# A change to a kernel

A Trainium2 kernel in Tile. Each change is traced through the code before it is run; then its result is given, and at the end why.

## The reference

~~~python
import numpy as np
import jax
import jax.numpy as jnp
def _softmax(x, axis=-1):
    return jax.nn.softmax(x, axis=axis)
def _gelu(x):
    return jax.nn.gelu(x, approximate=True)
def _silu(x):
    return jax.nn.silu(x)
def _sigmoid(x):
    return jax.nn.sigmoid(x)
def _layernorm(x, axis=-1, eps=1e-5):
    m = jnp.mean(x, axis=axis, keepdims=True)
    v = jnp.var(x, axis=axis, keepdims=True)
    return (x - m) / jnp.sqrt(v + eps)
def _scatter_add(tgt, idx, src, axis=0):
    return tgt.at[idx].add(src)
def _segment_sum(src, seg, n):
    return jax.ops.segment_sum(src, seg, n)
kernel_name = 'mk_adj_preln_d2_adj_256_894209'
def setup_inputs(seed: int = 0):
    np.random.seed(seed)
    _w = jnp.asarray
    def _rec_inputs():
        import jax
        import jax.numpy as jnp
        _gk = jax.random.key(seed)
        x = -0.0002928 + 1 * jax.random.normal(jax.random.fold_in(_gk, 1), (16, 1024, 256), jnp.float32)
        _a = jax.random.bernoulli(jax.random.fold_in(_gk, 2), 0.03125, (16, 1024, 1024))
        _a = jnp.logical_or(_a, jnp.eye(1024, dtype=bool))
        adj = _a.astype(jnp.int32)
        return x, adj
    x, adj = _rec_inputs()
    def _L0_gnn_setup():
        import jax, jax.numpy as jnp
        import numpy as np
        B, N, DIN, DOUT, H = (8, 2048, 256, 256, 8)
        HD = DOUT // H
        SCALE = HD ** (-0.5)
        key = jax.random.key(seed)
        ks = jax.random.split(key, 10)
        x = jax.random.normal(ks[0], (B, N, DIN), dtype=jnp.float32)
        adj = jax.random.randint(ks[1], (B, N, N), 0, 2, dtype=jnp.int32)
        eye = jnp.eye(N, dtype=jnp.int32)
        adj = jnp.maximum(adj, eye[None])
        s_in = (2.0 / DIN) ** 0.5
        s_out = (2.0 / DOUT) ** 0.5
        Wq = jax.random.normal(ks[2], (DOUT, DIN), dtype=jnp.float32) * s_in
        Wk = jax.random.normal(ks[3], (DOUT, DIN), dtype=jnp.float32) * s_in
        Wv = jax.random.normal(ks[4], (DOUT, DIN), dtype=jnp.float32) * s_in
        Wo = jax.random.normal(ks[5], (DOUT, DOUT), dtype=jnp.float32) * s_out
        bq = jnp.zeros((DOUT,), jnp.float32)
        bk = jnp.zeros((DOUT,), jnp.float32)
        bv = jnp.zeros((DOUT,), jnp.float32)
        bo = jnp.zeros((DOUT,), jnp.float32)
        return {'x': x, 'adj': adj, 'Wq': Wq, 'bq': bq, 'Wk': Wk, 'bk': bk, 'Wv': Wv, 'bv': bv, 'Wo': Wo, 'bo': bo}
    _L0_gnn_all = _L0_gnn_setup()
    _L0_gnn_in = {k: v for k, v in _L0_gnn_all.items() if k in ('Wq', 'bq', 'Wk', 'bk', 'Wv', 'bv', 'Wo', 'bo', )}
    del _L0_gnn_all
    def _L1_gnn_setup():
        import jax, jax.numpy as jnp
        import numpy as np
        LEAKY_SLOPE = 0.2
        NEG_INF = -9000000000000000.0
        def _edge_scores(h, a_k):
            e = jnp.einsum('bid,bjd->bij', h * a_k[:, 0], h)
            return jax.nn.leaky_relu(e, negative_slope=LEAKY_SLOPE)
        key = jax.random.key(seed)
        k1, k2, k3, k4, k5, k6 = jax.random.split(key, 6)
        B, N, D = (32, 512, 256)
        hidden = jax.random.normal(k1, (B, N, D), dtype=jnp.float32)
        adj = jax.random.randint(k2, (B, N, N), 0, 5, dtype=jnp.int32)
        a_0 = jax.random.normal(k3, (D, 1), dtype=jnp.float32)
        a_1 = jax.random.normal(k4, (D, 1), dtype=jnp.float32)
        a_2 = jax.random.normal(k5, (D, 1), dtype=jnp.float32)
        a_3 = jax.random.normal(k6, (D, 1), dtype=jnp.float32)
        return {'hidden': hidden, 'adj': adj, 'a_0': a_0, 'a_1': a_1, 'a_2': a_2, 'a_3': a_3}
    _L1_gnn_all = _L1_gnn_setup()
    _L1_gnn_in = {k: v for k, v in _L1_gnn_all.items() if k in ('a_0', 'a_1', 'a_2', 'a_3', )}
    del _L1_gnn_all
    return {
        "x": x,
        "adj": adj,
        "L0_gnn_Wq": _L0_gnn_in["Wq"],
        "L0_gnn_bq": _L0_gnn_in["bq"],
        "L0_gnn_Wk": _L0_gnn_in["Wk"],
        "L0_gnn_bk": _L0_gnn_in["bk"],
        "L0_gnn_Wv": _L0_gnn_in["Wv"],
        "L0_gnn_bv": _L0_gnn_in["bv"],
        "L0_gnn_Wo": _L0_gnn_in["Wo"],
        "L0_gnn_bo": _L0_gnn_in["bo"],
        "L1_gnn_a_0": _L1_gnn_in["a_0"],
        "L1_gnn_a_1": _L1_gnn_in["a_1"],
        "L1_gnn_a_2": _L1_gnn_in["a_2"],
        "L1_gnn_a_3": _L1_gnn_in["a_3"],
    }
def reference(x, adj, L0_gnn_Wq, L0_gnn_bq, L0_gnn_Wk, L0_gnn_bk, L0_gnn_Wv, L0_gnn_bv, L0_gnn_Wo, L0_gnn_bo, L1_gnn_a_0, L1_gnn_a_1, L1_gnn_a_2, L1_gnn_a_3):
    import jax
    import jax.numpy as jnp
    def _L0_gnn_ref(x, adj, Wq, bq, Wk, bk, Wv, bv, Wo, bo):
        import jax, jax.numpy as jnp
        import numpy as np
        B, N, DIN, DOUT, H = (8, 2048, 256, 256, 8)
        HD = DOUT // H
        SCALE = HD ** (-0.5)
        b, n, _ = x.shape
        def proj(W, bias):
            y = jnp.einsum('bnf,of->bno', x, W) + bias
            return y.reshape(b, n, H, HD).transpose(0, 2, 1, 3)
        Q, K, V = (proj(Wq, bq), proj(Wk, bk), proj(Wv, bv))
        scores = jnp.einsum('bhnd,bhmd->bhnm', Q, K) * SCALE
        mask = adj[:, None, :, :] == 0
        scores = jnp.where(mask, -jnp.inf, scores)
        attn = jax.nn.softmax(scores, axis=-1)
        attn = jnp.nan_to_num(attn, nan=0.0)
        out = jnp.einsum('bhnm,bhmd->bhnd', attn, V)
        out = out.transpose(0, 2, 1, 3).reshape(b, n, DOUT)
        return jnp.einsum('bno,po->bnp', out, Wo) + bo
    def _L1_gnn_ref(hidden, adj, a_0, a_1, a_2, a_3):
        import jax, jax.numpy as jnp
        import numpy as np
        LEAKY_SLOPE = 0.2
        NEG_INF = -9000000000000000.0
        def _edge_scores(h, a_k):
            e = jnp.einsum('bid,bjd->bij', h * a_k[:, 0], h)
            return jax.nn.leaky_relu(e, negative_slope=LEAKY_SLOPE)
        h = hidden
        e_0 = _edge_scores(h, a_0)
        e_1 = _edge_scores(h, a_1)
        e_2 = _edge_scores(h, a_2)
        e_3 = _edge_scores(h, a_3)
        scores = jnp.where(adj == 1, e_0, NEG_INF)
        scores = jnp.where(adj == 2, e_1, scores)
        scores = jnp.where(adj == 3, e_2, scores)
        scores = jnp.where(adj == 4, e_3, scores)
        alpha = jax.nn.softmax(scores, axis=-1)
        return jnp.einsum('bij,bjd->bid', alpha, h)
    h = jnp.maximum(_layernorm(x, axis=-1), 0.0)
    x = x + _L0_gnn_ref(h, adj, L0_gnn_Wq, L0_gnn_bq, L0_gnn_Wk, L0_gnn_bk, L0_gnn_Wv, L0_gnn_bv, L0_gnn_Wo, L0_gnn_bo)
    h = jnp.maximum(_layernorm(x, axis=-1), 0.0)
    x = x + _L1_gnn_ref(h, adj, L1_gnn_a_0, L1_gnn_a_1, L1_gnn_a_2, L1_gnn_a_3)
    return x
_drawn_inputs = setup_inputs
def setup_inputs(seed=0):
    import zlib
    import numpy as np
    out = dict(_drawn_inputs(seed))
    spreads = {'L0_gnn_bq': (0.0, 0.362),
     'L0_gnn_bk': (0.0, 0.8),
     'L0_gnn_bv': (0.0, 0.1),
     'L0_gnn_bo': (0.0, 0.1)}
    factors = {}
    for name, (base, spread) in spreads.items():
        noise = np.random.default_rng([zlib.crc32(name.encode()), seed]).standard_normal(out[name].shape)
        drawn = base * np.exp(spread * noise) if base else spread * noise
        out[name] = jnp.asarray(drawn.astype(out[name].dtype))
    for name, factor in factors.items():
        out[name] = (out[name] * factor).astype(out[name].dtype)
    return out
~~~

## The kernel

This version passes the check below. Parts that the changes do not touch are left out, as marked.

~~~python
from contextlib import ExitStack
import concourse.bass as bass
import concourse.tile as tile
from concourse import mybir
from concourse.masks import make_identity
from concourse._compat import with_exitstack
F32 = mybir.dt.float32
F32R = mybir.dt.float32r
BF16 = mybir.dt.bfloat16
I32 = mybir.dt.int32
U16 = mybir.dt.uint16
AF = mybir.ActivationFunctionType
ALU = mybir.AluOpType
AX = mybir.AxisListType
P = 128
HEADS = 8
HD = 32
GROUP = 4
N_KINDS = 4
EPS = 1e-5
# ... lines 21 to 27 stand in the diff
def by_chunk(place):
    return place.rearrange("p (c n) -> p c n", n=P)
@with_exitstack
def gnn_kernel(
    ctx: ExitStack,
# ... lines 33 to 35 left out
    wq: bass.AP,
    bq: bass.AP,
    wk: bass.AP,
# ... lines 39 to 48 left out
):
    nc = tc.nc
    B, N, D = x.shape
    NT = N // P
    NC = D // P
    SCALE = HD ** (-0.5)
    HALF = 512
    NB = P // HD
    LAG = NT + 1
    LEAD = NT + 1
    KEY_STEPS = (6, 9, 10, 13, 16, 20, 22, 24)
    KEPT = LAG + 1
    const = ctx.enter_context(tc.tile_pool(name="const", bufs=1))
    graph = ctx.enter_context(tc.tile_pool(name="graph", bufs=2))
    keys = ctx.enter_context(tc.tile_pool(name="keys", bufs=1))
    work = ctx.enter_context(tc.tile_pool(name="work", bufs=2))
    ptp = ctx.enter_context(tc.tile_pool(name="ptp", bufs=7))
    dram = ctx.enter_context(tc.tile_pool(name="dram", bufs=2, space=bass.MemoryType.DRAM))
    small = ctx.enter_context(tc.tile_pool(name="small", bufs=4))
    ps_s = ctx.enter_context(tc.tile_pool(name="ps_s", bufs=1, space=bass.MemoryType.PSUM))
    ps_tr = ctx.enter_context(tc.tile_pool(name="ps_tr", bufs=2, space=bass.MemoryType.PSUM))
    ps_acc = ctx.enter_context(tc.tile_pool(name="ps_acc", bufs=2, space=bass.MemoryType.PSUM))
    banks = [ps_acc.tile([P, 2, D], F32, tag=f"acc{i}", name=f"acc{i}", bufs=1) for i in range(2)]
    sums_place, brief, early, late = (banks[i // 2][:, i % 2, :] for i in range(4))
    sides = [ps_s.tile([P, N], F32, tag=f"s{i}", name=f"s{i}") for i in range(2)]
# ... lines 74 to 81 left out
    bo_t = const.tile([P, D], F32, name="bo_t")
    def load_biases():
# ... lines 84 to 88 left out
        for i in range(2):
            nc.sync.dma_start(
                out=bv_t[:, i * P : (i + 1) * P].rearrange("p (r d) -> p r d", r=2),
                in_=bv.rearrange("(r i d) -> i r d", i=2, r=2)[i].partition_broadcast(P),
            )
# ... lines 94 to 103 stand in the diff
        for fc in range(NC):
            for oc in range(NC):
                nc.tensor.transpose(tr[:, fc * NC + oc, :], rows[:, oc, fc * P : (fc + 1) * P], ident)
        if name == "wvT":
            for fc in range(NC):
                nc.vector.tensor_copy(
                    wt[:, fc].rearrange("p (i r d) -> p r i d", i=2, r=2),
# ... lines 111 to 117 stand in the diff
        n = mv.shape[1]
        def place(name, dtype=F32):
            if n <= 4:
                return small.tile([P, 4], dtype, tag=name, name=name)[:, :n]
            places.append(name)
            return many[:, len(places) * n - n : len(places) * n].bitcast(dtype)
        places = []
        if n > 4:
            many = work.tile([P, D], F32, tag="wide", name="many", bufs=1)
        ve = place("ve")
        g.tensor_scalar(ve, mv[:, :, 1], EPS, None, ALU.add)
        r = place("r")
        g.tensor_tensor(r, ve, less_half.to_broadcast([P, n]), ALU.pow)
        shift = place("shift")
        g.tensor_tensor(shift, mv[:, :, 0], r, ALU.mult)
        g.tensor_scalar(shift, shift, -1.0, None, ALU.mult)
        return r, shift
    def stats_place(n):
        if n > 4:
            return work.tile([P, n, nc.vector.BN_AGGR_DIM], F32, tag="h0", name="mv", bufs=1)
        return small.tile([P, 4, nc.vector.BN_AGGR_DIM], F32, tag="mv", name="mv")[:, :n, :]
    def stats_of(xt, mv):
        st = small.tile([P, nc.vector.BN_STATS_DIM], F32, tag="bnst")
        nc.vector.bn_stats(out=st, in_=xt)
        nc.vector.bn_aggr(out=mv, in_=st)
    qds, kds, vs, keysets, weights = {}, {}, {}, {}, {}
    class Piece:
        def __init__(self, b, first, n=1):
# ... lines 146 to 152 stand in the diff
                return ptp.tile(shape, dtype, tag=tag, name=tag)
            bufs = {"p": 4, "blocks": 3, "halves": 2 if self.n == 1 else 4, "qt": 2, "xin": 2}.get(tag, 1)
            return work.tile(shape, dtype, tag=tag, name=tag, bufs=bufs)
        def load(self, queue=nc.gpsimd):
            self.x = self.buffer(0, [P, self.n, D])
# ... lines 158 to 160 left out
        def stats(self):
            mv = stats_place(self.n)
            for t in range(self.n):
                stats_of(self.x[:, t, :], mv[:, t, :])
            self.norm = norm_of(mv)
        def normed(self):
            r, shift = self.norm
            self.h = self.buffer(1, [P, self.n, D])
            for t in range(self.n):
                nc.scalar.activation(
                    self.h[:, t, :], self.x[:, t, :], AF.Relu,
                    bias=shift[:, t : t + 1], scale=r[:, t : t + 1],
                )
        def turn(self):
            self.hT = self.buffer(2, [P, NC, self.n * P])
            self.hTm = self.buffer(4, [P, NC, self.n * P])
            for c in range(NC):
                if self.n > 1:
                    tr = ps_tr.tile([P, self.n, P], F32, tag="tr", name="trn0")
                elif c == 0:
                    tr = by_chunk(late)
# ... lines 182 to 192 left out
        def turned(self):
            nc.scalar.copy(self.hT, self.h_ps)
            nc.scalar.copy(
                self.hTm.rearrange("p c (k b) -> p c k b", b=NB),
                self.h_ps.rearrange("p c (b k) -> p c k b", b=NB),
            )
        def project(self, which, oc):
            wT, bias = ((weights["wkT"], bk_t), (weights["wqT"], bq_t))[which]
            b, w = self.b, self.n * P
            if b not in kds:
                kds[b] = dram.tile([NC, P, 2, N], F32, tag="kd", name=f"kd_{b}")
            if b not in qds and which == 1:
                qds[b] = dram.tile([NT, NC, P, 2, 2, P], F32, tag="qd", name=f"qd_{b}")
# ... lines 206 to 212 stand in the diff
                    lhsT=wT[:, fc, oc * P : (oc + 1) * P],
                    rhs=(self.hT, self.hTm)[which][:, fc, :],
                    start=(fc == 0),
                    stop=(fc == NC - 1),
                )
            self.projected.append((which, oc, ps, bias))
        def high(self):
            which, oc, ps, bias = self.projected.pop(0)
            halves = self.buffer(3, [P, 2 * self.n * P], F32R)
            order = "p (w t n) -> p w t n" if which == 0 else "p (t w n) -> p w t n"
            parts = halves.rearrange(order, w=2, n=P)
            ps = ps.rearrange("p (t n) -> p t n", n=P)
            nc.scalar.activation(parts[:, 0], ps, AF.Identity, bias=bias[:, oc : oc + 1])
            self.halved.append((which, oc, ps, bias, halves, parts))
        def split(self):
            which, oc, ps, bias, halves, parts = self.halved.pop(0)
            nc.vector.scalar_tensor_tensor(
                parts[:, 1], ps, bias[:, oc : oc + 1], parts[:, 0].bitcast(F32), ALU.add, ALU.subtract
            )
            halves = halves.bitcast(F32)
            if which == 0:
                self.write_keys(oc, halves, nc.sync)
            elif self.n > 1:
                to = qds[self.b][self.first : self.first + self.n, oc]
                for twice in range(2):
                    (nc.sync, nc.scalar)[twice].dma_start(
                        out=to[:, :, twice].rearrange("t p w n -> p t (w n)"),
                        in_=halves.rearrange("p (t x) -> p t x", t=self.n),
                    )
            else:
                self.queries.append((oc, halves))
        def raised(self, which):
            self.full = work.tile([P, NC, P], F32, tag="wide", name="full", bufs=1)
            for _ in range(NC):
                _, oc, ps, bias = self.projected.pop(0)
                nc.scalar.activation(self.full[:, oc], ps, AF.Identity, bias=bias[:, oc : oc + 1])
# ... lines 249 to 269 left out
        def values(self):
            b = self.b
            if b not in vs:
                vs[b] = graph.tile([P, NT, D], F32, tag="v", name=f"v_{b}")
            for t in range(self.n):
                ps = late if self.n == 1 else ps_tr.tile([P, D], F32, tag="tr", name="vproj")
                self.vproj = ps
                for i, hT in enumerate((self.hTm, self.hT)):
                    for fc in range(NC):
                        nc.tensor.matmul(
                            ps[:, i * P : (i + 1) * P],
                            lhsT=hT[:, fc, t * P : (t + 1) * P],
                            rhs=weights["wvT"][:, fc, i * P : (i + 1) * P],
                            start=(fc == 0),
                            stop=(fc == NC - 1),
                        )
                if self.n > 1:
                    self.biased(t)
        def biased(self, t=0):
            nc.vector.tensor_tensor(vs[self.b][:, self.first + t, :], self.vproj, bv_t, ALU.add)
    def load_key(b, h):
        kt = keys.tile([P, N], F32R, tag=f"k{h}", name=f"k{h}_{b}")
        c, r = divmod(h, GROUP)
        nc.sync.dma_start(
            out=kt.bitcast(F32),
            in_=kds[b][c, r * HD : (r + 1) * HD]
            .rearrange("d w n -> (d w) n").unsqueeze(1).to_broadcast([2 * HD, 2, N]),
        )
        keysets.setdefault(b, {})[h] = kt
# ... lines 299 to 302 left out
    def blocks_of(p):
        blocks = work.tile([P, NB, NT, HD], F32, tag="blocks", bufs=3)
# ... lines 305 to 312 left out
    h1s, x1ds, masks = {}, {}, {}
    h1T = const.tile([P, NC, N], F32, name="h1T")
    mirror = const.tile([P, NT // 2, NT // 2, P], F32, name="mirror")
    def mirrored(t, first, end):
        half = NT // 2
# ... lines 318 to 320 left out
        for j in range(first, min(end, half)):
            row, at = (half - 1, t) if j == half - 1 else (half - 2, t + j - 1)
            places.append(mirror[:, row, at : at + 1, :])
        if end > half:
            places.append(mirror[:, t, max(first, half) - half : end - half, :])
        return places
    def mirrored_block(t, j):
        return mirrored(t, j, j + 1)[0][:, 0, :]
    kinds_seen = const.tile([P, B * NT], F32, name="kinds_seen")
    class Attend:
        def __init__(self, b, t):
# ... lines 332 to 337 stand in the diff
            nc.sync.dma_start(out=self.qt.bitcast(F32), in_=q)
        def load(self):
            self.adj = work.tile([P, N], I32, tag="adj", bufs=1)
            (nc.gpsimd if self.b + self.t else nc.sync).dma_start(
                out=self.adj, in_=mixed(adj[self.b, self.rows, :])
            )
        def load_nodes(self):
            self.xb = work.tile([P, D], F32, tag="xb", bufs=1)
            nc.gpsimd.dma_start(out=self.xb, in_=mixed(x[self.b, self.rows, :]))
        def mask(self):
            nc.gpsimd.tensor_scalar(self.neg, self.adj, 0.0, MASKED, ALU.is_equal, ALU.mult)
            self.sums = small.tile([P, HEADS], F32, tag="sums")
        def add_bias(self):
            nc.gpsimd.tensor_tensor(self.xb, self.xb, bo_t, ALU.add)
        def flag(self):
            i = self.b * NT + self.t
            self.neg = work.tile([P, N], BF16, tag="neg", bufs=KEPT)
            masks[self.b, self.t] = self.neg
            nc.scalar.activation(
# ... lines 357 to 363 stand in the diff
                    self.ps[:, cols],
                    lhsT=self.qt[:, h, :],
                    rhs=keysets[self.b][h][:, cols],
                    start=True,
                    stop=True,
                )
        def softmax_max(self, h):
# ... lines 371 to 387 stand in the diff
            self.turned[h] = placed(self.blocks, ptp.tile([P, N], F32, tag="pT", name="pT"))
        def reciprocals(self):
            rec = small.tile([P, HEADS], F32, tag="rec")
            nc.vector.tensor_scalar(rec, self.sums, 1e-30, None, ALU.max)
            nc.vector.reciprocal(rec, rec)
            self.wide = work.tile([P, HEADS, HD], F32, tag="wide", bufs=1)
            nc.gpsimd.tensor_copy(self.wide, rec.unsqueeze(2).to_broadcast([P, HEADS, HD]))
        def turn_reciprocals(self):
            self.rec_ps = by_chunk(brief)
# ... lines 397 to 400 left out
            self.recT = work.tile([P, NC, P], F32, tag="x1b", bufs=1)
            nc.scalar.copy(self.recT, self.rec_ps)
        def combine(self, g):
            for j in range(NT):
                for r in range(GROUP):
                    h = g * GROUP + r
                    nc.tensor.matmul(
                        sums_place[r * HD : (r + 1) * HD, g * P : (g + 1) * P],
                        lhsT=vs[self.b][:, j, place_of(h) : place_of(h) + HD],
                        rhs=self.turned[h][:, j],
                        start=(j == 0),
                        stop=(j == NT - 1),
                    )
        def combined(self):
# ... lines 415 to 421 stand in the diff
                )
        def residual(self):
            self.x1 = work.tile([P, D], F32, tag="x1", bufs=1)
            nc.vector.tensor_tensor(self.x1, self.y, self.xb, ALU.add)
        def keep(self):
            if self.t == 0:
                x1ds[self.b] = dram.tile([N, D], F32, tag=f"x1d{self.b}", name=f"x1d_{self.b}", bufs=1)
            nc.sync.dma_start(out=x1ds[self.b][self.rows, :], in_=self.x1)
        def normed(self):
            if self.t == 0:
                h1s[self.b] = graph.tile([P, NT, D], F32, tag="h1", name=f"h1_{self.b}")
            r, shift = self.norm
            nc.scalar.activation(
                h1s[self.b][:, self.t, :], self.x1, AF.Relu, bias=shift[:, 0:1], scale=r[:, 0:1]
            )
        def turn_normed(self):
            tr = by_chunk(brief)
# ... lines 439 to 446 left out
    def norms(tile_0, piece):
        both = [(a, x) for a, x in ((tile_0, tile_0 and tile_0.x1), (piece, piece and piece.x[:, 0, :])) if a]
        if both:
            mv = stats_place(len(both))
            for i, (_, xt) in enumerate(both):
                stats_of(xt, mv[:, i, :])
            r, shift = norm_of(mv)
            for i, (a, _) in enumerate(both):
                a.norm = r[:, i : i + 1], shift[:, i : i + 1]
    def turn_half(p, pT, half, copy=nc.scalar.copy):
        tr = ps_tr.tile([P, 4, P], F32, tag="tr", name="trp")
        for j in range(4):
            jj = half * 4 + j
            nc.tensor.transpose(tr[:, j, :], p[:, jj * P : (jj + 1) * P], ident)
        copy(pT[:, half * 4 : half * 4 + 4, :], tr)
    class Edges:
        def __init__(self, b, t, last=False):
            self.b, self.t, self.last = b, t, last
            self.rows = slice(t * P, (t + 1) * P)
# ... lines 466 to 472 stand in the diff
        def prepare(self):
            self.ha = self.buffer("ha", [P, NC, P])
            for c in range(NC):
                nc.gpsimd.tensor_scalar(
                    self.ha[:, c].rearrange("p (k b) -> p k b", b=NB),
                    h1T[:, c, self.rows].rearrange("p (b k) -> p k b", b=NB),
                    a_t[:, c, 0:1], 0.0, ALU.mult, ALU.add,
                )
        def score(self, nh):
            first, end = nh * NT // 2, (nh + 1) * NT // 2
            for j in range(first, min(end, self.t)):
                block = self.side[:, j * P : (j + 1) * P]
                nc.tensor.transpose(
                    block.rearrange("p (b k) -> p k b", b=NB), mirrored_block(j, self.t), ident
                )
            cols = slice(max(first, self.t) * P, end * P)
            if self.t < end:
                for c in range(NC):
                    nc.tensor.matmul(
                        self.side[:, cols],
                        lhsT=self.ha[:, c, :],
                        rhs=h1T[:, c, cols],
                        start=(c == 0),
                        stop=(c == NC - 1),
                    )
        def keep(self, nh):
            first, end = max(nh * NT // 2, self.t + 1), (nh + 1) * NT // 2
# ... lines 500 to 507 left out
        def softmax_max(self):
            self.sel = self.buffer("sel", [P, N])
            self.top = small.tile([P, 1], F32, tag="top")
            nc.vector.tensor_tensor_reduce(
                out=self.sel, in0=self.side, in1=masks[self.b, self.t], scale=-SLOPE, scalar=3e38,
                op0=ALU.add, op1=ALU.min, accum_out=self.top,
            )
# ... lines 515 to 518 left out
        def leak(self):
            self.nmx = small.tile([P, 1], F32, tag="nmx1")
# ... lines 521 to 528 left out
        def softmax_exp(self):
            self.total = small.tile([P, 1], F32, tag="total")
            nc.scalar.activation(
                self.sel, self.sel, AF.Exp, bias=self.nmx, scale=-1.0, accum_out=self.total
            )
        def load_nodes(self):
            self.x1 = self.buffer("x1b", [P, D])
            nc.gpsimd.dma_start(out=self.x1, in_=x1ds[self.b][self.rows, :])
        def turn_blocks(self):
            self.blocks = blocks_of(self.sel)
        def place_blocks(self):
            self.pT = placed(self.blocks, self.buffer("pT1", [P, N]))
        def gather(self, half):
# ... lines 542 to 555 stand in the diff
        for t in range(NT):
            rows = slice(t * P, (t + 1) * P)
            xt = work.tile([P, D], F32, tag="x1", bufs=1)
            nc.sync.dma_start(out=xt, in_=in_order(x1ds[b][rows, :]))
            mv = stats_place(1)
            stats_of(xt, mv[:, 0, :])
            r, shift = norm_of(mv)
            nc.scalar.activation(h1[:, t, :], xt, AF.Relu, bias=shift[:, 0:1], scale=r[:, 0:1])
            tr = by_chunk((early, brief)[t % 2])
            for c in range(NC):
                nc.tensor.transpose(tr[:, c, :], h1[:, t, c * P : (c + 1) * P], ident)
            nc.scalar.copy(h1T[:, :, rows], tr)
        for t in range(NT):
# ... lines 569 to 571 left out
            xt = work.tile([P, D], F32, tag="x1b", bufs=1)
            nc.sync.dma_start(out=xt, in_=in_order(x1ds[b][rows, :]))
            code = work.tile([P, N], BF16, tag="neg", bufs=KEPT)
# ... lines 575 to 577 left out
            for k in range(N_KINDS):
                ha = work.tile([P, NC, P], F32, tag="ha", bufs=1)
# ... lines 580 to 583 left out
                is_k = work.tile([P, N], U16, tag="neg", bufs=KEPT)
# ... lines 585 to 599 left out
            pT = ptp.tile([P, NT, P], F32, tag="pT1", name="pT1g", bufs=1)
# ... lines 601 to 605 left out
            rec = small.tile([P, 1], F32, tag="rec1")
            nc.vector.reciprocal(rec, total)
            ot = work.tile([P, D], F32, tag="h0", bufs=1)
# ... lines 609 to 615 left out
    def piece_of(s):
        s += LEAD
        return Piece(*divmod(s, NT)) if s < B * NT else None
    with tc.manual_schedule():
        first = [Piece(0, 0, 4), Piece(0, 4, 4)]
        piece_was, piece_next = Piece(1, 0), piece_of(0)
        now, nxt = attend_of(0), attend_of(1)
        for piece in first:
            piece.load(nc.sync)
        load_weights()
        piece_was.load(nc.sync)
# ... lines 627 to 661 stand in the diff
        piece_was.turned()
        for oc in range(NC):
            piece_was.project(0, oc)
        piece_was.raised(0)
        gone = was = None
        for s in range(B * NT + 1):
            b, t = divmod(s, NT)
            def load_keys(h, end):
                if t == NT - 1 and b + 1 < B and 2 * h + end in KEY_STEPS:
                    load_key(b + 1, KEY_STEPS.index(2 * h + end))
                if t == 0 and 0 < b < B and 2 * (HEADS + h) + end in KEY_STEPS:
                    load_key(b, KEY_STEPS.index(2 * (HEADS + h) + end))
            nxt2, edge_nxt, piece_nxt = attend_of(s + 2), edges_of(s + 1), piece_of(s + 1)
            for h in range(HEADS):
                ending, eh = (now, h - 1) if h >= 1 else (was, HEADS - 1)
                turning, th = (now, h - 2) if h >= 2 else (was, HEADS + h - 2)
                load_keys(h, 0)
                if now:
# ... lines 680 to 697 stand in the diff
                    gone.turned_normed()
                if ending:
                    ending.softmax_exp(eh)
                if h == 3 and was:
                    was.turned_reciprocals()
                if h == 3 and edge:
                    edge.bend()
                    edge.keep(1)
                if h == 3:
                    if was:
                        was.combine(1)
                    if piece_was:
# ... lines 710 to 716 stand in the diff
                    turning.turn(th, 0)
                    turning.turn(th, 1)
                if h == 0:
                    if edge:
                        edge.score(0)
                    if gone:
                        gone.normed()
                    if edge_was:
                        edge_was.turn_blocks()
                        edge_was.place_blocks()
                if h == 1:
                    if gone:
                        gone.turn_normed()
                    if piece_was:
                        piece_was.project(1, 0)
                        piece_was.project(1, 1)
                    if was:
                        was.reciprocals()
# ... lines 735 to 754 left out
                if h == 4:
                    if was:
                        was.output()
                    if piece_was:
                        piece_was.raised(1)
                        piece_was.halve(1)
                    if piece:
                        piece.normed()
                    if piece_was:
                        piece_was.write_queries()
                    if edge_nxt:
# ... lines 766 to 778 stand in the diff
                    if was:
# ... lines 780 to 793 stand in the diff
            piece_was, piece = piece, piece_nxt
        gone.normed()
        gone.turn_normed()
        gone.turned_normed()
        tiles = [edge_was, edge] + [edges_of(B * NT + LAG - NT + t) for t in range(1, NT)]
        for i in range(1, len(tiles) + 2):
            edge = tiles[i] if i < len(tiles) else None
            if edge:
                edge.score(0)
                edge.score(1)
            if i <= len(tiles):
                tiles[i - 1].turn_blocks()
                tiles[i - 1].place_blocks()
            if i >= 3:
                tiles[i - 3].store()
            if i >= 2:
                tiles[i - 2].load_nodes()
            if edge:
                edge.keep(0)
                edge.keep(1)
                edge.softmax_max()
                edge.bend()
                edge.leak()
# ... lines 817 to 825 left out
        turned = ps_tr.tile([B, P], F32, tag="tr", name="seenT")
# ... lines 827 to 829 left out
        row = ps_tr.tile([1, B], F32, tag="tr", name="row")
# ... lines 831 to 866 left out
~~~

## The check

Each version is built for the chip and then run in the instruction-level simulator with its race detector on. The run must end, and the outputs must be finite and agree with the reference within bounds. A version can fail by a data race, a semaphore race, a deadlock, NaN or inf, wrong values, a read of memory that it has not written, or a refusal by the build. The simulator fills memory that was never written with NaN and refuses most reads of bytes that still belong to an earlier tile. Tile gives a tile its slot at its first write; tiles of one tag take their slots in the order in which the code first writes them, while other ready work may be reordered; a deadlock over slots is found when the kernel is built.

## Change 1, to the kernel above

~~~diff
--- before.py
+++ after.py
@@ -21,7 +21,10 @@
 SLOPE = 0.2
 NEG_INF = -9000000000000000.0
 MASKED = -1e30
-BY_BLOCKS = (0, 1, 4, 5)
+MIXED = (0, 1, 4, 5)
+BY_BLOCKS = {7: (0, 1), 0: (4, 5)}
+def by_blocks(t):
+    return BY_BLOCKS.get(t, MIXED)
 def place_of(h):
     return (h // 2 % 2) * P + (h // 4) * 2 * HD + (h % 2) * HD
 FLOOR = 1e28
@@ -94,10 +97,10 @@
         nc.sync.dma_start(out=bo_t, in_=bo.partition_broadcast(P))
     weight_rows = {}
     def load_weights():
-        for w, name in ((wk, "wkT"), (wq, "wqT"), (wv, "wvT"), (wo, "woT")):
+        for w, name in ((wq, "wqT"), (wk, "wkT"), (wv, "wvT"), (wo, "woT")):
             weight_rows[name] = work.tile([P, NC, D], F32, tag="p", name=f"{name}_rows", bufs=4)
             nc.sync.dma_start(out=weight_rows[name], in_=w.rearrange("(c p) f -> p c f", p=P))
-    def transposed_weight(name):
+    def transposed_weight(name, copy=nc.vector.tensor_copy):
         rows = weight_rows[name]
         wt = const.tile([P, NC, D], F32, name=name)
         tr = ps_tr.tile([P, 4, P], F32, tag="tr", name=f"{name}_tr")
@@ -111,7 +114,7 @@
                     tr[:, fc * NC : (fc + 1) * NC].rearrange("p r (i d) -> p r i d", i=2),
                 )
         else:
-            nc.vector.tensor_copy(wt.rearrange("p c f -> p (c f)"), tr.rearrange("p c f -> p (c f)"))
+            copy(wt.rearrange("p c f -> p (c f)"), tr.rearrange("p c f -> p (c f)"))
         return wt
     def norm_of(mv):
         g = nc.gpsimd
@@ -146,7 +149,7 @@
             self.b, self.first, self.n = b, first, n
             self.cols = slice(first * P, (first + n) * P)
             self.projected, self.halved, self.queries = [], [], []
-            self.tags = ("xin", "h0", "hT", "halves", "hTm") if n == 1 else ("pT", "pT", "qt", "p", "blocks")
+            self.tags = ("xin", "h0", "hT", "halves", "hTm") if n == 1 else ("pT", "pT", "pT", "p", "blocks")
         def buffer(self, i, shape, dtype=F32):
             tag = self.tags[i]
             if tag == "pT":
@@ -206,7 +209,7 @@
             if self.n > 1:
                 ps = ps_tr.tile([P, w], F32, tag="tr", name="proj")
             else:
-                ps = (late, early)[which][:, oc * P : (oc + 1) * P]
+                ps = (brief, early)[which][:, oc * P : (oc + 1) * P]
             for fc in range(NC):
                 nc.tensor.matmul(
                     ps,
@@ -332,6 +335,7 @@
             self.b, self.t = b, t
             self.rows = slice(t * P, (t + 1) * P)
             self.probs, self.turned = {}, {}
+            self.second = (1, 3, 5, 7) if b * NT + t < LAG else (4, 6)
         def load_queries(self):
             self.qt = work.tile([P, HEADS, P], F32R, tag="qt")
             q = qds[self.b][self.t].rearrange("c (r d) u w n -> (d u w) (c r) n", d=HD)
@@ -357,7 +361,7 @@
                 self.neg, self.adj, AF.Square, bias=less_half, accum_out=kinds_seen[:, i : i + 1]
             )
         def scores(self, h):
-            self.ps = sides[h in (4, 6)]
+            self.ps = sides[h in self.second]
             for nh in range(N // HALF):
                 cols = slice(nh * HALF, (nh + 1) * HALF)
                 nc.tensor.matmul(
@@ -371,17 +375,27 @@
             p = work.tile([P, N], F32, tag="p", bufs=4)
             nmx = small.tile([P, 1], F32, tag="nmx")
             nc.vector.tensor_tensor_reduce(
-                out=p, in0=sides[h in (4, 6)], in1=self.neg, scale=-SCALE, scalar=FLOOR,
+                out=p, in0=sides[h in self.second], in1=self.neg, scale=-SCALE, scalar=FLOOR,
                 op0=ALU.add, op1=ALU.min, accum_out=nmx,
             )
             self.probs[h] = (p, nmx)
         def softmax_exp(self, h):
             p, nmx = self.probs[h]
-            nc.scalar.activation(p, p, AF.Exp, bias=nmx, scale=-1.0, accum_out=self.sums[:, h : h + 1])
+            to, of = p, p
+            if (h in MIXED) != (h in by_blocks(self.t)):
+                was = p
+                p = work.tile([P, N], F32, tag="p", bufs=4)
+                orders = "p (j q b) -> p j b q", "p (j b q) -> p j b q"
+                if h not in MIXED:
+                    orders = "p (j b q) -> p j q b", "p (j q b) -> p j q b"
+                to, of = (a.rearrange(order, b=NB, q=HD) for a, order in zip((p, was), orders))
+                self.probs[h] = p, nmx
+            nc.scalar.activation(to, of, AF.Exp, bias=nmx, scale=-1.0, accum_out=self.sums[:, h : h + 1])
         def turn(self, h, half):
             if half == 0:
                 self.turned[h] = ptp.tile([P, NT, P], F32, tag="pT", name="pT")
-            turn_half(self.probs[h][0], self.turned[h], half)
+            copy = nc.vector.tensor_copy if h in MIXED else nc.scalar.copy
+            turn_half(self.probs[h][0], self.turned[h], half, copy)
         def turn_blocks(self, h):
             self.blocks = blocks_of(self.probs[h][0])
         def place_blocks(self, h):
@@ -415,7 +429,7 @@
             self.oT = work.tile([P, NC, P], F32, tag="h0", bufs=1)
             nc.vector.tensor_tensor(self.oT, by_chunk(sums_place), self.recT, ALU.mult)
         def output(self):
-            self.y = late
+            self.y = brief
             for g in range(NC):
                 nc.tensor.matmul(
                     self.y, lhsT=self.oT[:, g, :], rhs=weights["woT"][:, g, :], start=(g == 0), stop=(g == NC - 1)
@@ -466,7 +480,8 @@
             self.side = sides[t % 2 if last else 1]
             self.tags = {"sel": ("p", 4), "pT1": ("pT", 7)} if last else {}
             if last and t % 2:
-                self.tags |= {"ha": ("hT", 1), "x1b": ("x1", 1)}
+                self.tags |= {"ha": ("hT", 1), "x1b": ("x1", 1), "h0": ("xb", 1)}
+            self.sums = (late if t % 2 else sums_place) if last else early
         def buffer(self, tag, shape):
             tag, bufs = self.tags.get(tag, (tag, 1))
             return (ptp if tag in ("pT", "pT1") else work).tile(shape, F32, tag=tag, name=tag, bufs=bufs)
@@ -542,14 +557,14 @@
             for j in range(half * NT // 2, (half + 1) * NT // 2):
                 for a in range(NB):
                     nc.tensor.matmul(
-                        sums_place[a * HD : (a + 1) * HD, :], lhsT=self.pT[:, j, a], rhs=h1s[self.b][:, j, :],
+                        self.sums[a * HD : (a + 1) * HD, :], lhsT=self.pT[:, j, a], rhs=h1s[self.b][:, j, :],
                         start=(j == 0), stop=(j == NT - 1),
                     )
         def store(self):
             rec = small.tile([P, 1], F32, tag="rec1")
             nc.vector.reciprocal(rec, self.total)
-            ot = work.tile([P, D], F32, tag="h0", bufs=1)
-            nc.vector.scalar_tensor_tensor(ot, sums_place, rec, self.x1, ALU.mult, ALU.add)
+            ot = self.buffer("h0", [P, D])
+            nc.vector.scalar_tensor_tensor(ot, self.sums, rec, self.x1, ALU.mult, ALU.add)
             nc.sync.dma_start(out=mixed(out[self.b, self.rows, :]), in_=ot)
     def layer_1_of_kinds(b):
         h1 = graph.tile([P, NT, D], F32, tag="h1", name=f"h1g_{b}")
@@ -627,35 +642,36 @@
         now.load()
         load_biases()
         piece_next.load(nc.sync)
-        mv = stats_place(NT)
         for piece in first:
-            for t in range(piece.n):
-                stats_of(piece.x[:, t, :], mv[:, piece.first + t, :])
-        r, shift = norm_of(mv)
-        for piece in first:
-            piece.norm = tuple(a[:, piece.first : piece.first + piece.n] for a in (r, shift))
-            piece.normed()
-        for name in ("wkT", "wqT", "wvT", "woT"):
+            piece.stats()
+        for name in ("wqT", "wkT"):
+            weights[name] = transposed_weight(name, nc.scalar.copy)
+        def projected(piece, which):
+            for oc in range(NC):
+                piece.project(which, oc)
+                piece.high()
+                piece.split()
+        first[0].normed()
+        first[0].turn()
+        first[1].normed()
+        projected(first[0], 1)
+        for name in ("wvT", "woT"):
             weights[name] = transposed_weight(name)
+        first[1].turn()
+        projected(first[0], 0)
+        now.load_queries()
+        projected(first[1], 0)
+        for h in range(4):
+            load_key(0, h)
+        projected(first[1], 1)
+        for h in range(4, HEADS):
+            load_key(0, h)
         piece_was.stats()
-        for piece in first:
-            piece.turn()
-        for which in range(2):
-            for piece in first:
-                for oc in range(NC):
-                    piece.project(which, oc)
-                    piece.high()
-                    piece.split()
-            if which == 0:
-                for h in range(HEADS):
-                    load_key(0, h)
-        now.load_queries()
         piece_was.normed()
         now.flag()
         now.mask()
         nxt.load()
-        for piece in first:
-            piece.values()
+        first[0].values()
         piece, edge, edge_was = piece_next, None, None
         piece.stats()
         piece_was.turn()
@@ -680,18 +696,16 @@
                     now.scores(h)
                 if h == 0 and piece_was:
                     piece_was.halve(0)
+                if s == 0 and h == 1:
+                    first[1].values()
                 if h == 3 and edge:
                     edge.softmax_max()
+                if now:
+                    now.softmax_max(h)
                 if h == 5:
                     if was:
                         was.residual()
                     norms(was, piece_nxt)
-                if h == 6 and edge_was:
-                    edge_was.gather(1)
-                if now:
-                    now.softmax_max(h)
-                if h == 6 and edge_was:
-                    edge_was.store()
                 if h == 1 and edge:
                     edge.keep(0)
                 if h == 2 and gone:
@@ -710,7 +724,10 @@
                         piece_was.biased()
                     if was:
                         was.combined()
-                if turning and th in BY_BLOCKS:
+                if h == 5 and piece:
+                    piece.turn()
+                    piece.turned()
+                if turning and th in by_blocks(turning.t):
                     turning.turn_blocks(th)
                     turning.place_blocks(th)
                 elif turning:
@@ -766,13 +783,6 @@
                         edge_nxt.prepare()
                     if nxt2:
                         nxt2.load()
-                if h == 5:
-                    if edge_was:
-                        edge_was.gather(0)
-                    if piece:
-                        piece.turn()
-                    if piece:
-                        piece.turned()
                 if h == 6:
                     if edge:
                         edge.softmax_exp()
@@ -780,14 +790,18 @@
                         was.keep()
                     if now:
                         now.load_nodes()
+                if h == 7:
                     if piece:
                         piece.project(0, 0)
                         piece.project(0, 1)
-                if h == 7:
+                    if edge_was:
+                        edge_was.gather(0)
+                        edge_was.gather(1)
+                        edge_was.store()
+                    if piece:
+                        piece.raised(0)
                     if now:
                         now.combine(0)
-                    if piece:
-                        piece.raised(0)
                 load_keys(h, 1)
             gone, was, now, nxt = was, now, nxt, nxt2
             edge_was, edge = edge, edge_nxt
~~~

### Trace

1. The diff, in order.
- `MIXED`, `BY_BLOCKS`, `by_blocks(t)`: heads turned by blocks are (0,1) at t=7, (4,5) at t=0, otherwise (0,1,4,5).
- Weights load as wq, wk, wv, wo (tag "p"), and `transposed_weight` takes a copy engine.
- `hT` of a four-tile piece moves from "qt" to "pT".
- `project(0)` goes from `late` to `brief`, and `output` from `late` to `brief`.
- `self.second` picks sides[1] for odd heads when the tile index is below 9, otherwise for (4,6).
- `softmax_exp` may write a new "p" tile with columns reordered, and `turn` picks its copy engine.
- `Edges.sums` is `early`, or `late`/`sums_place` for last tiles. `ot` goes to "xb" on odd last tiles.
- The prologue is reordered, and `first[1].values()` moves to s=0, h=1.
- `softmax_max` moves ahead of `residual`. `piece.turn`/`turned` come earlier in h=5, `project(0)` moves to h=7, and `gather`/`store` move to h=7.

2. Column order in `softmax_exp`. Only heads in MIXED and outside `by_blocks` take the new branch, since every `by_blocks` set is a subset of MIXED. `to` is "p (j q b) -> p j b q" and `of` is "p (j b q) -> p j b q", so key j*128+b*32+q lands at j*128+q*4+b. Do the values expect that? `values` uses `self.hTm` for columns 0:128, and hTm is "(k b)" from "(b k)", so partition k*4+b. `place_of(h)` gives below 128 exactly when h//2%2 is 0: heads 0, 1, 4, 5. The orders match. Key (b=1, q=2) goes to position 9 and its value sits in partition 9.

3. Operands there: both views are [128, 8, 4, 32], a partition and three free dims, all within one row. Source and destination are different tiles, so nothing is overwritten in place. `accum_out` sums the same 1024 results. `self.probs[h]` is rebound before `turn` reads it.

4. "p" slots, four of them. At t=7:
- h=5: p3, p4, p5 and e4 are live, four in all. `turn(3)` then frees p3, and exp(4) frees p4.
- h=6: p6 and e5 take those two, beside e4 and p5. `turn(4)` frees e4.
- h=7: p7 takes p5's slot or e4's.

Rotating strictly, p4..p7 with e4, e5 take slots 0,1,2,3,0,1, and next p0 takes 2, p1 takes 3, e0 takes 0, p2 takes 1, e1 takes 2. Could p1 meet p6 in slot 3? `turn(6)` is issued at h=0, before p1's `softmax_max`. p2 meets p7, turned at h=1. e1 meets p0, freed by exp(0) at h=1. Every wait points backward, so no cycle forms.

5. "p" in the prologue. The rows fill four slots. wq and wk are transposed first, and `projected(first[0], 1)` needs two halves and finds those two slots. wv and wo are transposed before `projected(first[0], 0)`. A third half before that would only have waited for the first half's stores, and NC is 2.

6. "pT", seven slots. Prologue: x0, x1, h0, hT0, h1, hT1 are six at most. hT1 and its "blocks" tile live until s=0, h=1. The first `turned[0]` is at h=2, and the first head block at s=0 is th=4 at h=6. In the loop, turned 0..5 are six before `combine(0)` frees four. Heads 4 to 7 plus the next tile's 0 make five before `combine(1)` at h=3. This fits. Sizes are [2,512] fp32, 4 KiB, the slot's own size.

7. Prologue data. `now.load_queries()` reads qds[0][0], and `projected(first[0], 1)` writes tiles 0..3 for both oc and both copies. Keys load only after both pieces' `projected(..., 0)`. `first[0].norm` now comes from `stats()` with n=4, taking the `small` branch for every name; nothing still reads the wide `mv`. `vs[0]` tiles 4..7 are written at s=0, h=1, and the first reader is `combine(0)` at h=7.

8. `brief`. Per step: turn_normed h=1, turned_normed h=2, reciprocals read out at h=3 (their write is left out, but `turned_reciprocals` must follow it), output h=4, residual h=5, project(0) and raised(0) h=7. Each value is consumed before the next write. `early` carries project(1) h=1, raised(1) h=4, gather and store h=7. `late` carries values until `biased` at h=3, then turn/turned at h=5. Intervals are disjoint.

9. Accumulation bits. `brief` shares a bank with `sums_place`, and `early` with `late`. The Trainium skill's PSUM page states that a `first_mm` clears the whole bank's bits in the quadrants it writes, leaving data alone. Does any start fall inside an open group? `gather(0)` and `gather(1)` now run back to back on `early`, with the project(0) groups closed before them and combine(0) after. combine(0) finishes every group in its call; its columns 0:128 keep their data through `output`-like starts until `combined`. Formerly gather was split over h=5 and h=6, so this is narrower. The tail's gather lines are left out; the old tail used one region for all tiles, so each tile's group had to close before the next one.

10. `self.second`. At s=8 sides[1] holds head 7, read by `softmax_max(7)`. The first edge appears with tile index 9 (LAG=9), whose `score(0)` at s=9, h=0 is issued later. From tile 9 on, heads 4 and 6 use sides[1], after the edge's `softmax_max` at h=3. Scores and max use the same tuple.

11. Later gather against reuse. h1s has two slots. Batch 0's last tile, 7, is edge_was at s=17 and now gathers at h=7. h1s[2] is first written by gone tile 16 at s=18, h=0. One head step later, yet still earlier. pT1's next `place_blocks` is at the following h=0. x1b is next written by `recT` at h=3 of the next step.

12. "h0": oT h=3 read at h=4, piece.h h=4 read by turn at h=5, ot at h=7; sequential. "xb" for odd last tiles is a [P, 256] tile with bufs=1, and the last `residual` is at s=128, before the tail. Tail stores: tile 119 from `early`, 120 from `sums_place`, 121 from `late`; 122 reuses `sums_place`, and `store` for i-3 precedes the later work of that iteration.

13. `piece.turn` at h=5 reads h written at h=4. Its new hT/hTm overwrite piece_was's, last read by project(1) at h=1 and by values, whose result `biased` takes at h=3. Space: no tag is added, and "qt" only loses users.

14. Weighing: nothing found fails on any schedule. The riskiest new access is the reordered "p" tile for heads 4,5 at t=7 and 0,1 at t=0; its order is closed by `for i, hT in enumerate((self.hTm, self.hT))` and its slot by exp(h-1) freeing the old tile. Next is the late gather against h1s[2], closed by `gone.normed()` standing at h=0 of the next step. The left-out tail lines remain a small doubt. The forecast is that the version will pass.

Verdict before the run: it passes the check (chance of passing: 90 in 100).

### Result

The version passed the check. It also gave the right result on a Trainium2 chip.

## Why change 1 passed

A near version gave wrong values:

~~~text
output 0 (16, 1024, 256): relative error 1.401e-01 (under 2e-2 is asked for); farthest at (11, 231, 105): 0.05336654186248779 for 3.190957546234131
~~~

From that version to this one (the hunks that bear on the fault; 16 others are left out):

~~~diff
--- before.py
+++ after.py
@@ -22,5 +22,8 @@
 NEG_INF = -9000000000000000.0
 MASKED = -1e30
-BY_BLOCKS = (0, 1, 2, 4, 5)
+MIXED = (0, 1, 4, 5)
+BY_BLOCKS = {7: (0, 1), 0: (4, 5)}
+def by_blocks(t):
+    return BY_BLOCKS.get(t, MIXED)
 def place_of(h):
     return (h // 2 % 2) * P + (h // 4) * 2 * HD + (h % 2) * HD
@@ -378,9 +382,19 @@
         def softmax_exp(self, h):
             p, nmx = self.probs[h]
-            nc.scalar.activation(p, p, AF.Exp, bias=nmx, scale=-1.0, accum_out=self.sums[:, h : h + 1])
+            to, of = p, p
+            if (h in MIXED) != (h in by_blocks(self.t)):
+                was = p
+                p = work.tile([P, N], F32, tag="p", bufs=4)
+                orders = "p (j q b) -> p j b q", "p (j b q) -> p j b q"
+                if h not in MIXED:
+                    orders = "p (j b q) -> p j q b", "p (j q b) -> p j q b"
+                to, of = (a.rearrange(order, b=NB, q=HD) for a, order in zip((p, was), orders))
+                self.probs[h] = p, nmx
+            nc.scalar.activation(to, of, AF.Exp, bias=nmx, scale=-1.0, accum_out=self.sums[:, h : h + 1])
         def turn(self, h, half):
             if half == 0:
                 self.turned[h] = ptp.tile([P, NT, P], F32, tag="pT", name="pT")
-            turn_half(self.probs[h][0], self.turned[h], half)
+            copy = nc.vector.tensor_copy if h in MIXED else nc.scalar.copy
+            turn_half(self.probs[h][0], self.turned[h], half, copy)
         def turn_blocks(self, h):
             self.blocks = blocks_of(self.probs[h][0])
@@ -711,14 +725,16 @@
                     if was:
                         was.combined()
-                for i in (th, th + 1) if h == 3 else (th,) if h != 4 else ():
-                    if turning and i in BY_BLOCKS:
-                        turning.turn_blocks(i)
-                        turning.place_blocks(i)
-                    elif turning:
-                        turning.turn(i, 0)
-                        turning.turn(i, 1)
+                if h == 5 and piece:
+                    piece.turn()
+                    piece.turned()
+                if turning and th in by_blocks(turning.t):
+                    turning.turn_blocks(th)
+                    turning.place_blocks(th)
+                elif turning:
+                    turning.turn(th, 0)
+                    turning.turn(th, 1)
                 if h == 0:
-                    if was:
-                        was.combine(0)
+                    if edge:
+                        edge.score(0)
                     if gone:
                         gone.normed()
~~~

The easiest place to break is the pairing between the key order inside a turned head and the order of its value rows. `for i, hT in enumerate((self.hTm, self.hT))` gives value columns 0 to 127 the mixed row order and columns 128 to 255 the plain one, and `place_of` sends heads 0, 1, 4, 5 to the first half. Without a reorder, block transposes must therefore serve only those heads. Where one of them takes the TensorE transpose (4, 5 at t=7; 0, 1 at t=0), `if (h in MIXED) != (h in by_blocks(self.t))` makes the exponential write key b*32+q of a block to q*4+b. The rule comes from the code.

The near version had `BY_BLOCKS = (0, 1, 2, 4, 5)`. At h=3 its loop took i=1 and 2, so head 2 went through `turn_blocks`. But `place_of(2)` is 128, the plain half, and its exponential reordered nothing. Head 2's weights met the wrong nodes' values in every tile, finite throughout, which fits relative error 1.401e-01. That this is the whole of the error is likely; no run isolates it. The bodies of `blocks_of` and `placed` are left out, but the passing heads 0, 1, 4, 5 pair their output with `hTm`.

The trace in hindsight. The forecast was right. Step 2 decided it: it matched q*4+b in the weights with k*4+b in `hTm` and recounted `place_of` for heads 0, 1, 4, 5, the pairing that the near version breaks for head 2. Step 4's recount of the four "p" slots closed the added tile. Steps 10 to 12 rest on the left-out `edges_of` for the lag of 9 and the `last` flag, though tile numbers 119 to 121 agree with the printed tail. Step 8 rests on the left-out write of the reciprocals and step 9 on the left-out tail gathers. The result settles those doubts for this version, on simulator and chip.

To carry over. When a change alters which heads use a block-wise transpose, check for every head and tile index that the key order it yields equals the row order of the value columns that `place_of` assigns, or that a reorder closes the difference.
